# A change to a kernel

A Trainium2 kernel in Tile for eight cores. Each change is traced through the code before it is run; then its result is given, and at the end why.

## The inputs

From the reference program:

~~~python
kernel_name = 'mk_macaron_d1_jaxref_r8_5bdc24'
~~~

The reference program's inputs, by name, type and shape, before any split over the cores:

~~~text
L0_attn_x: bfloat16 [1, 2048, 256]
L0_attn_Wq: bfloat16 [256, 256]
L0_attn_Wk: bfloat16 [256, 256]
L0_attn_Wv: bfloat16 [256, 256]
L0_attn_Wo: bfloat16 [256, 256]
L0_ffn_gate_w: bfloat16 [64, 256]
L0_ffn_w_gate: bfloat16 [64, 96, 256]
L0_ffn_w_up: bfloat16 [64, 96, 256]
L0_ffn_w_down: bfloat16 [64, 256, 96]
~~~

## The kernel

This version passes the check below.

~~~python
import math
import numpy as np
import concourse.bass as bass
from concourse import mybir
F32 = mybir.dt.float32
BF16 = mybir.dt.bfloat16
AF = mybir.ActivationFunctionType
ALU = mybir.AluOpType
GROUPS = [list(range(8))]
S, D, E, F, H, DK = 2048, 256, 64, 96, 16, 16
NCH, CH, OWN = 4, 512, 64
CAP = 2 * S * 8 // E
EPS = 1e-5
def input_shard_spec():
    e = ("core_a", "core_b", "hbm")
    return {
        "L0_ffn_w_gate": (e, None, None),
        "L0_ffn_w_up": (e, None, None),
        "L0_ffn_w_down": (e, None, None),
    }
def kernel(tc, ins, outs):
    nc = tc.nc
    PSUM = bass.MemoryType.PSUM
    x = ins["L0_attn_x"]
    out = outs[0]
    pid_sp = nc.sync.partition_id()
    pid_act = nc.scalar.partition_id()
    ident_np = np.eye(128, dtype=np.float32)
    sel_np = np.zeros((128, 4, 128), np.float32)
    for p in range(128):
        for c in range(4):
            sel_np[32 * c + p // 16, c, p] = 0.25
    low_np = np.zeros((128, 128), np.float32)
    for k in range(128):
        for m in range(128):
            if k % 32 < 8 and m % 32 == k % 32 and k // 32 < m // 32:
                low_np[k, m] = 1.0
    tri_np = np.triu(np.ones((128, 128), np.float32))
    inv = np.exp(-math.log(10000.0) * np.arange(0, DK, 2, dtype=np.float32) / DK).astype(np.float32)
    fr_np = np.arange(S, dtype=np.float32)[:, None] * inv[None, :]
    rope_np = np.concatenate([np.cos(fr_np), -np.sin(fr_np), np.sin(fr_np)], axis=1).astype(np.float32)
    rope_np = np.ascontiguousarray(rope_np.reshape(NCH, 8, OWN, 24))
    ident_d = nc.inline_tensor(ident_np, name="ident_const")
    low_d = nc.inline_tensor(low_np, name="low_const")
    rope_d = nc.inline_tensor(rope_np, name="rope_const")
    sum_np = np.zeros((128, 4, OWN), np.float32)
    for p in range(128):
        for b in range(4):
            sum_np[p, b, 4 * (p % 16) + b] = 1.0
    seltri_d = nc.inline_tensor(np.concatenate([sel_np.reshape(128, 512), tri_np, sum_np.reshape(128, 256)], axis=1), name="seltri_const")
    from contextlib import ExitStack
    with ExitStack() as es:
        cst = es.enter_context(tc.sbuf_pool(name="cst", bufs=1))
        wk = es.enter_context(tc.sbuf_pool(name="wk", bufs=2))
        ps = es.enter_context(tc.tile_pool(name="ps", bufs=1, space=PSUM))
        def mmtile(shape, dtype=F32, name="mm"):
            return ps.tile(shape, dtype, name=name, tag="mm", bufs=7)
        xpair = cst.tile([128, 2, D], BF16, name="xpair")
        for h in range(2):
            (nc.sync, nc.scalar)[h].dma_start(
                out=xpair[64 * h:64 * h + 64],
                in_=x[0].rearrange("(q h r i) d -> h i r q d", q=2, h=2, r=8)[h][:, bass.ds((pid_sp, pid_act)[h], 1), :, :].rearrange("i r q d -> i (r q) d"),
            )
        ident = cst.tile([128, 128], F32, name="ident")
        nc.gpsimd.dma_start(out=ident[:], in_=ident_d[:, :])
        gwn = cst.tile([E, D], BF16, name="gwn")
        nc.scalar.dma_start(out=gwn[:], in_=ins["L0_ffn_gate_w"][:, :])
        wgn = cst.tile([128, 6, D], BF16, name="wgn")
        nc.sync.dma_start(out=wgn[:], in_=ins["L0_ffn_w_gate"].rearrange("e f d -> (e f) d").rearrange("(p j) d -> p j d", j=6))
        wun = cst.tile([128, 6, D], BF16, name="wun")
        nc.scalar.dma_start(out=wun[:], in_=ins["L0_ffn_w_up"].rearrange("e f d -> (e f) d").rearrange("(p j) d -> p j d", j=6))
        low = cst.tile([128, 128], F32, name="low")
        nc.sync.dma_start(out=low[:], in_=low_d[:, :])
        seltri = cst.tile([128, 896], BF16, name="seltri")
        nc.gpsimd.dma_start(out=seltri[:], in_=seltri_d[:, :])
        sel = seltri[:, 0:512].rearrange("p (c m) -> p c m", c=4)
        tri = seltri[:, 512:640]
        summ = seltri[:, 640:896].rearrange("p (b m) -> p b m", b=4)
        wdn = cst.tile([128, 2, 8, F], BF16, name="wdn")
        for k in range(2):
            nc.sync.dma_start(out=wdn[:, k], in_=ins["L0_ffn_w_down"].rearrange("e (k d) f -> k d e f", k=2)[k])
        wan = cst.tile([128, 4, 2, D], BF16, name="wan")
        rope = cst.tile([OWN, NCH, 24], F32, name="rope")
        xown = cst.tile([OWN, NCH, D], BF16, name="xown")
        def late_loads(after):
            ds = [nc.sync.dma_start(
                out=rope[:],
                in_=rope_d[:, :, :, :].rearrange("c r i k -> i r c k")[:, bass.ds(pid_sp, 1), :, :].rearrange("i r c k -> i (r c) k"),
            )]
            ds.append(nc.sync.dma_start(
                out=xown[:],
                in_=x[0].rearrange("(c r i) d -> i r c d", c=NCH, r=8)[:, bass.ds(pid_sp, 1), :, :].rearrange("i r c d -> i (r c) d"),
            ))
            for t, nm in enumerate(["Wq", "Wk", "Wv", "Wo"]):
                ds.append(nc.sync.dma_start(out=wan[:, t], in_=ins["L0_attn_" + nm].rearrange("(k p) d -> p k d", p=128)))
            for d in ds:
                tc.add_manual_dep(d.ins, after.ins.name, mybir.DependencyInfo(mybir.DependencyClass.Sync, mybir.DependencyReason.DATA), reason="loads behind the first exchange")
        identb = cst.tile([128, 128], BF16, name="identb")
        nc.vector.tensor_copy(identb[:], ident[:])
        mhalf = cst.tile([128, 2], F32, name="mhalf")
        nc.vector.memset(mhalf[:], -0.5)
        ones = cst.tile([128, CH], BF16, name="ones")
        nc.vector.memset(ones[:], 1.0)
        gwT = cst.tile([128, 2, E], F32, name="gwT")
        wgT = cst.tile([128, 6, 2, 128], BF16, name="wgT")
        wuT = cst.tile([128, 6, 2, 128], BF16, name="wuT")
        wdT = cst.tile([128, 6, D], BF16, name="wdT")
        wqkvT = cst.tile([128, 2, 3, D], BF16, name="wqkvT")
        woT = cst.tile([128, 2, D], BF16, name="woT")
        xT = {(st, c): cst.tile([128, 8, 2 * OWN], BF16, name=f"xT{st}_{c}") for st in (1, 3) for c in range(NCH)}
        wr1 = cst.tile([128, 8, OWN], BF16, name="wr1")
        nc.vector.memset(wr1[:], 0.0)
        wr3 = [cst.tile([8, 8, OWN], BF16, name=f"wr3_{c}") for c in range(NCH)]
        yr = {(st, c): cst.tile([128, 4, D], BF16, name=f"yr{st}_{c}") for st in (1, 3) for c in range(NCH)}
        qkvT = [cst.tile([128, 3, 8, OWN], BF16, name=f"qkvT{c}") for c in range(NCH)]
        for c in range(NCH):
            nc.vector.memset(qkvT[c][0:64, 2], 0.0)
        cr = [cst.tile([OWN, 8, 32], BF16, name=f"cr{c}") for c in range(NCH)]
        fr = [cst.tile([OWN, 8, D], BF16, name=f"fr{c}") for c in range(NCH)]
        flags = cst.tile([16, 8, 4], BF16, name="flags")
        okay = cst.tile([128, NCH, 8], BF16, name="okay")
        shared = [t[:] for t in [flags, *xT.values(), wr1, *wr3, *yr.values(), *qkvT, *cr, *fr]]
        V = [cst.tile([128, 4, 2, 17], BF16, name=f"V{c}") for c in range(NCH)]
        for c in range(NCH):
            nc.vector.memset(V[c][:, :, :, 16:17], 1.0)
        x1 = cst.tile([OWN, NCH, D], F32, name="x1")
        x2 = cst.tile([OWN, NCH, D], F32, name="x2")
        cp = [0]
        def evac(o, i):
            cp[0] += 1
            if cp[0] % 2:
                nc.vector.tensor_copy(o, i)
            else:
                nc.scalar.copy(o, i)
        def prep_gate():
            p = mmtile([128, 2, E], BF16, "pgw")
            for k in range(2):
                nc.tensor.transpose(p[:, k, :], gwn[:, k * 128:(k + 1) * 128], identb[:E, :E])
            nc.vector.tensor_copy(gwT[:], p[:])
        def prep_gu(which):
            for j0 in range(0, 6, 2):
                for src, dst in (((wgn, wgT), (wun, wuT))[which],):
                    p = mmtile([128, 2, 2, 128], BF16, "pw")
                    for j in range(2):
                        for k in range(2):
                            nc.tensor.transpose(p[:, j, k, :], src[:, j0 + j, k * 128:(k + 1) * 128], identb[:])
                    nc.scalar.copy(dst[:, j0:j0 + 2], p[:])
        def prep_down():
            for j0 in range(0, 6, 2):
                p = mmtile([128, 2, D], BF16, "pd")
                for j in range(2):
                    for k in range(2):
                        v = wdn[:, k].rearrange("d e (a j) -> d e a j", j=6)[:, :, :, j0 + j]
                        nc.tensor.transpose(p[:, j, k * 128:(k + 1) * 128], v, identb[:])
                nc.vector.tensor_copy(wdT[:, j0:j0 + 2], p[:])
        def prep_attn():
            for t in range(4):
                for k in range(2):
                    p = mmtile([128, D], BF16, "pa")
                    for kk in range(2):
                        nc.tensor.transpose(p[:, kk * 128:(kk + 1) * 128], wan[:, t, kk, k * 128:(k + 1) * 128], identb[:])
                    if t == 3:
                        evac(woT[:, k], p[:])
                        yield
                        continue
                    o = wqkvT[:, k, t, :].rearrange("p (j s a) -> p j s a", j=2, s=8)
                    for j in range(2):
                        if t < 2:
                            evac(o[:, j].rearrange("p s (o m) -> p s o m", o=2),
                                 p[:].rearrange("p (s j m o) -> p j s o m", s=8, j=2, o=2)[:, j])
                        else:
                            evac(o[:, j], p[:].rearrange("p (s j a) -> p j s a", s=8, j=2)[:, j])
                    yield
        fast = ExitStack()
        es.enter_context(fast)
        cc = fast.enter_context(tc.collective(replica_groups=GROUPS, shared_outs=shared, sems=4 + 1 + 4 + 4 + 8 + 4 + 4 + 4 + 1, stream="all"))
        free = list(cc.sems)
        slow = []
        def send(*legs):
            if slow:
                with tc.collective(replica_groups=GROUPS, shared_outs=[leg[0] for leg in legs], sems=1, stream="slow") as one:
                    (s0,) = one.sems
                    tot = sum(one.remote_dma_broadcast_einops(dst, src, remote_sem=s0, **{kind: pat}) for dst, src, kind, pat in legs)
                    one.wait_inc(s0, tot, acquire=[leg[0] for leg in legs])
                return None
            s0 = free.pop()
            tot = 0
            for dst, src, kind, pat in legs:
                tot += cc.remote_dma_broadcast_einops(dst, src, remote_sem=s0, **{kind: pat})
            return s0, tot
        def recv(s, *dst):
            if s is None:
                return
            cc.wait_inc(s[0], s[1], acquire=list(dst))
        sx, sw, sy, sq, sc_, sf = {}, {}, {}, {}, {}, {}
        def rstd(mv, n, m):
            ve = wk.tile([128, 2], F32, name="bnve")
            nc.vector.tensor_scalar_add(ve[:n, :m], mv, EPS)
            rs = wk.tile([128, 2], F32, name="bnrs")
            nc.gpsimd.tensor_tensor(rs[:n, :m], ve[:n, :m], mhalf[:n, :m], op=ALU.pow)
            return rs
        def layernorm(src, dst):
            st = wk.tile([OWN, 6], F32, name="bnst")
            nc.vector.bn_stats(st[:], src)
            mv = wk.tile([OWN, 2], F32, name="bnmv")
            nc.vector.bn_aggr(mv[:], st[:])
            rs = rstd(mv[:, 1:2], OWN, 1)
            nc.vector.tensor_scalar(out=dst, in0=src, scalar1=mv[:, 0:1], scalar2=rs[:OWN, 0:1], op0=ALU.subtract, op1=ALU.mult)
        def topk(pl, n, q):
            lg = wk.tile([128, 2, E], F32, name="lg")
            nc.vector.tensor_copy(lg[:n, :q], pl[:])
            m8 = wk.tile([128, 2, 8], F32, name="m8")
            nm = wk.tile([128, 2], F32, name="nm")
            ex = wk.tile([128, 2, E], F32, name="ex")
            sm = wk.tile([128, 2], F32, name="sm")
            rp = wk.tile([128, 2, E], F32, name="rp")
            rc = wk.tile([128, 2], F32, name="rc")
            pr = wk.tile([128, 2, E], F32, name="pr")
            wt = wk.tile([128, 2, E], BF16, name="wt")
            for a in range(q):
                nc.vector.max(m8[:n, a], lg[:n, a])
            nc.vector.tensor_scalar_mul(nm[:n, :q], m8[:n, :q, 0], -1.0)
            for a in range(q):
                nc.scalar.activation(ex[:n, a], lg[:n, a], AF.Exp, bias=nm[:n, a:a + 1], accum_out=sm[:n, a:a + 1])
                nc.vector.match_replace(out=rp[:n, a], in_to_replace=m8[:n, a], in_values=lg[:n, a], imm_value=-3.0e38)
            mk = wk.tile([128, 2, E], F32, name="mk")
            nc.vector.tensor_tensor(mk[:n, :q], lg[:n, :q], rp[:n, :q], op=ALU.is_gt)
            nc.vector.reciprocal(rc[:n, :q], sm[:n, :q])
            for a in range(q):
                nc.vector.tensor_scalar(out=pr[:n, a], in0=ex[:n, a], scalar1=rc[:n, a:a + 1], scalar2=1e-30, op0=ALU.mult, op1=ALU.max)
            nc.vector.tensor_tensor(wt[:n, :q], pr[:n, :q], mk[:n, :q], op=ALU.mult)
            return wt
        wkp1 = cst.tile([128, CH], BF16, name="wkp1")
        xs1 = cst.tile([128, NCH, 2, OWN], BF16, name="xs1")
        def route1_a():
            st = wk.tile([128, 2, 6], F32, name="bnst2")
            mv = wk.tile([128, 2, 2], F32, name="bnmv2")
            for q in range(2):
                nc.vector.bn_stats(st[:, q], xpair[:, q])
            for q in range(2):
                nc.vector.bn_aggr(mv[:, q], st[:, q])
            rs = rstd(mv[:, :, 1], 128, 2)
            for q in range(2):
                xn = wk.tile([128, D], F32, name="xn")
                nc.vector.tensor_scalar(out=xn[:], in0=xpair[:, q], scalar1=mv[:, q, 0:1], scalar2=rs[:, q:q + 1], op0=ALU.subtract, op1=ALU.mult)
                p = mmtile([128, 2, 128], F32, "pxt")
                for k in range(2):
                    nc.tensor.transpose(p[:, k, :], xn[:, k * 128:(k + 1) * 128], ident[:])
                (nc.scalar.copy, nc.vector.tensor_copy)[q](xs1[:, 2 * q:2 * q + 2], p[:].rearrange("p k (c i) -> p c k i", c=2))
                for c in (2 * q, 2 * q + 1):
                    sx[1, c] = send((xT[1, c][:], xs1[:, c].rearrange("p k i -> p (k i)"), "repeat", "R p f -> S p R f"))
                xf = wk.tile([128, 2, 128], F32, name="xf1")
                last = (nc.vector.tensor_copy, nc.scalar.copy)[q](xf[:], p[:])
                if q == 1:
                    late_loads(last)
                yield xf
        def route1_b(xfs, meanwhile):
            pl = mmtile([128, 2, E], F32, "plg")
            for q in range(2):
                for k in range(2):
                    nc.tensor.matmul(pl[:, q], lhsT=xfs[q][:, k, :], rhs=gwT[:, k, :], start=(k == 0), stop=(k == 1))
            wt = topk(pl, 128, 2)
            meanwhile()
            yield
            pw = mmtile([E, 2, 128], BF16, "pwt")
            for q in range(2):
                nc.tensor.transpose(pw[:, q], wt[:, q], identb[:])
            ws = cst.tile([E, NCH, OWN], BF16, name="ws1")
            nc.vector.tensor_copy(ws[:].rearrange("e (q h) i -> e q (h i)", q=2), pw[:])
            sw[1] = send(*[(wr1[32 * c:32 * c + 8], ws[:, c], "rearrange", "R (S e) i -> S e R i") for c in range(NCH)])
        def gate1():
            recv(sw[1], wr1[:])
            wrf = wr1[:].rearrange("e r i -> e (r i)")
            ind = wk.tile([128, CH], BF16, name="ind")
            nc.vector.tensor_single_scalar(ind[:], wrf, 0.0, op=ALU.is_gt)
            cs = wk.tile([128, CH], F32, name="cs")
            nc.vector.tensor_tensor_scan(cs[:], ones[:], ind[:], initial=0.0, op0=ALU.mult, op1=ALU.add)
            pt = mmtile([128, 1], F32, "ptot")
            nc.tensor.matmul(pt[:], lhsT=low[:], rhs=cs[:, CH - 1:CH], start=True, stop=True)
            co = wk.tile([128, 1], F32, name="capoff")
            nc.vector.tensor_scalar(out=co[:], in0=pt[:], scalar1=-1.0, scalar2=float(CAP), op0=ALU.mult, op1=ALU.add)
            nc.vector.scalar_tensor_tensor(out=wkp1[:], in0=cs[:], scalar=co[:], in1=wrf, op0=ALU.is_le, op1=ALU.mult)
        def route3(c):
            xn = wk.tile([OWN, D], F32, name="xn3")
            layernorm(x2[:, c, :], xn[:])
            yield
            p = mmtile([128, 2, OWN], F32, "pxt")
            for k in range(2):
                nc.tensor.transpose(p[:, k, :], xn[:, k * 128:(k + 1) * 128], ident[:OWN, :OWN])
            xs = cst.tile([128, 2 * OWN], BF16, name=f"xs3_{c}")
            nc.scalar.copy(xs[:], p[:].rearrange("p a b -> p (a b)"))
            xf = wk.tile([128, 2, OWN], F32, name="xf")
            nc.vector.tensor_copy(xf[:], p[:])
            sx[3, c] = send((xT[3, c][:], xs[:], "repeat", "R p f -> S p R f"))
            yield
            pl = mmtile([OWN, 1, E], F32, "plg")
            for k in range(2):
                nc.tensor.matmul(pl[:, 0], lhsT=xf[:, k, :], rhs=gwT[:, k, :], start=(k == 0), stop=(k == 1))
            wt = topk(pl, OWN, 1)
            yield
            pw = mmtile([E, OWN], BF16, "pwt")
            nc.tensor.transpose(pw[:], wt[:OWN, 0], identb[:OWN, :OWN])
            ws = cst.tile([E, OWN], BF16, name=f"ws3_{c}")
            nc.vector.tensor_copy(ws[:], pw[:])
            sw[3, c] = send((wr3[c][:], ws[:], "rearrange", "R (S e) i -> S e R i"))
            yield
        cum = {}
        def gate3(c):
            recv(sw[3, c], wr3[c][:])
            wrf = wr3[c][:].rearrange("e r i -> e (r i)")
            ind = wk.tile([8, CH], BF16, name="ind3")
            nc.vector.tensor_single_scalar(ind[:], wrf, 0.0, op=ALU.is_gt)
            cs = wk.tile([8, CH], F32, name="cs3")
            nc.vector.tensor_tensor_scan(cs[:], ones[:8], ind[:], initial=(0.0 if c == 0 else cum[c - 1][:, CH - 1:CH]), op0=ALU.mult, op1=ALU.add)
            cum[c] = cs
            wkp = wk.tile([8, CH], BF16, name="wkp3")
            nc.vector.scalar_tensor_tensor(out=wkp[:], in0=cs[:], scalar=float(CAP), in1=wrf, op0=ALU.is_le, op1=ALU.mult)
            return wkp
        def moe(st, c, silu, late=0):
            wkp = [None]
            def gate():
                if st == 3 and wkp[0] is None and (3, c) in sw:
                    wkp[0] = gate3(c)
            recv(sx[st, c], xT[st, c][:])
            xt = xT[st, c]
            hs = []
            sc = None
            held = []
            def scores():
                gate()
                psc = mmtile([128, CH], F32, "psc")
                if st == 1:
                    nc.tensor.matmul(psc[:], lhsT=sel[:, c], rhs=wkp1[:], start=True, stop=True)
                else:
                    nc.tensor.matmul(psc[:], lhsT=sel[:8, 0], rhs=wkp[0][:], start=True, stop=True)
                t = wk.tile([128, CH], BF16, name="sc")
                nc.scalar.activation(t[:], psc[:], AF.Copy, scale=2.0 if silu else 1.0)
                return t
            def product(j, a, u):
                b = wk.tile([128, CH], BF16, name="hb", bufs=3)
                nc.vector.tensor_tensor(b[:], u[:], sc[:], op=ALU.mult)
                h = wk.tile([128, CH], BF16, name="h", bufs=9)
                (nc.vector if j in ((1, 3, 5) if late else (3, 5)) else nc.gpsimd).tensor_tensor(h[:], a[:], b[:], op=ALU.mult)
                hs.append(h)
            for j in range(6):
                if j == late - 1:
                    gate()
                pg = mmtile([128, CH], F32, "pg")
                pu = mmtile([128, CH], F32, "pu")
                for dst, w in ((pg, wgT), (pu, wuT)):
                    for k in range(2):
                        nc.tensor.matmul(dst[:], lhsT=w[:, j, k, :], rhs=xt[:, :, k * OWN:(k + 1) * OWN], start=(k == 0), stop=(k == 1))
                if j == 0 and not late:
                    sc = scores()
                a = wk.tile([128, CH], BF16, name="ha", bufs=7)
                if silu:
                    nc.scalar.activation(a[:], pg[:], AF.Silu)
                else:
                    th = wk.tile([128, CH], F32, name="th", bufs=2)
                    nc.scalar.activation(th[:], pg[:], AF.Tanh, scale=0.5)
                    nc.vector.scalar_tensor_tensor(out=a[:], in0=th[:], scalar=1.0, in1=pg[:], op0=ALU.add, op1=ALU.mult)
                if j < late:
                    ub = wk.tile([128, CH], BF16, name="hu", bufs=6)
                    nc.scalar.copy(ub[:], pu[:])
                    held.append((j, a, ub))
                    yield
                    if j == late - 1:
                        sc = scores()
                        for one in held:
                            product(*one)
                        yield
                else:
                    product(j, a, pu)
                    yield
            ysend = cst.tile([128, 4, D], BF16, name=f"ysend{c}")
            for q in range(2):
                yp = mmtile([128, 2, D], F32, "yp")
                for j in range(6):
                    hv = hs[j][:].rearrange("p (s a b) -> p b s a", s=8, b=4)
                    for b in range(2):
                        nc.tensor.matmul(yp[:, b, :], lhsT=hv[:, 2 * q + b], rhs=wdT[:, j, :],
                                         start=(j == 0 and b == 0), stop=(j == 5), skip_group_check=True)
                nc.scalar.copy(ysend[:, 2 * q:2 * q + 2], yp[:])
                if q == 0:
                    yield
            sy[st, c] = send((yr[st, c][:], ysend[:], "rearrange", "R (S a) b d -> S (R a) b d"))
            yield
        def reduce_y(st, c, last):
            recv(sy[st, c], yr[st, c][:])
            p = mmtile([OWN, D], F32, "pry")
            for b in range(4):
                nc.tensor.matmul(p[:], lhsT=summ[:, b, :], rhs=yr[st, c][:, b, :], start=(b == 0), stop=(b == 3 and not last))
            return p
        def post1(c):
            p = reduce_y(1, c, True)
            nc.tensor.matmul(p[:], lhsT=identb[:OWN, :OWN], rhs=xown[:, c, :], start=False, stop=True)
            xn = wk.tile([OWN, D], BF16, name="xn2")
            layernorm(p[:], xn[:])
            nc.scalar.copy(x1[:, c, :], p[:])
            yield
            p = mmtile([128, 2, OWN], BF16, "pxt2")
            for k in range(2):
                nc.tensor.transpose(p[:, k, :], xn[:, k * 128:(k + 1) * 128], identb[:OWN, :OWN])
            xt = wk.tile([128, 2, OWN], BF16, name="xt2")
            nc.vector.tensor_copy(xt[:], p[:])
            yield
            pqk = mmtile([OWN, 2 * D], F32, "pqk")
            pv = mmtile([OWN, D], F32, "pv")
            for k in range(2):
                nc.tensor.matmul(pqk[:], lhsT=xt[:, k, :], rhs=wqkvT[:, k, 0:2, :], start=(k == 0), stop=(k == 1))
            for k in range(2):
                nc.tensor.matmul(pv[:], lhsT=xt[:, k, :], rhs=wqkvT[:, k, 2, :], start=(k == 0), stop=(k == 1))
            qb = wk.tile([OWN, 3 * D], BF16, name="qb")
            t1 = wk.tile([OWN, 64, 8], F32, name="t1", bufs=1)
            nc.vector.tensor_tensor(t1[:], pqk[:].rearrange("p (n m) -> p n m", m=8), rope[:, c, 0:8].unsqueeze(1).to_broadcast([OWN, 64, 8]), op=ALU.mult)
            t2 = wk.tile([OWN, 32, 2, 8], F32, name="t2", bufs=1)
            qv = pqk[:].rearrange("p (n o m) -> p n o m", o=2, m=8)
            for o in range(2):
                nc.vector.tensor_tensor(t2[:, :, o, :], qv[:, :, 1 - o, :], rope[:, c, 8 + 8 * o:16 + 8 * o].unsqueeze(1).to_broadcast([OWN, 32, 8]), op=ALU.mult)
            nc.vector.tensor_tensor(qb[:, :2 * D], t1[:].rearrange("p n m -> p (n m)"), t2[:].rearrange("p n o m -> p (n o m)"), op=ALU.add)
            nc.scalar.copy(qb[:, 2 * D:], pv[:])
            yield
            pt = mmtile([128, 6, OWN], BF16, "pqt")
            for t in range(6):
                nc.tensor.transpose(pt[:, t, :], qb[:, t * 128:(t + 1) * 128], identb[:OWN, :OWN])
            qs = cst.tile([128, 2, 3, OWN], BF16, name=f"qs{c}")
            nc.vector.tensor_copy(qs[:].rearrange("p j t i -> p t j i"), pt[:].rearrange("p (t j) i -> p t j i", j=2))
            sq[c] = send(*[(qkvT[c][32 * g:32 * g + 16], qs[:, g % 2], "rearrange", "R (S a) t i -> S a t R i") for g in range(4)])
            yield
            recv(sq[c], qkvT[c][:])
            pvt = mmtile([128, 4, 64], BF16, "pvt")
            vf = qkvT[c][0:64, 2].rearrange("p r i -> p (r i)")
            for b in range(4):
                nc.tensor.transpose(pvt[:, b, :], vf[:, b * 128:(b + 1) * 128], identb[:64, :64])
            nc.vector.tensor_copy(V[c][:, :, :, 0:16], pvt[:].rearrange("p b (j a) -> p b j a", j=2)[:, :, :, 0:16])
            yield
        def attn(c):
            o = ps.tile([128, 4, 2, 17], F32, name="ops", tag="acc", bufs=1)
            qf = qkvT[c][:, 0].rearrange("p r i -> p (r i)")
            blocks = [(kc, kb) for kc in range(c + 1) for kb in range(4)]
            first = [True]
            def av(unit, final):
                for i, (kc, kb, lo, pts) in enumerate(unit):
                    r0 = 0 if lo == 128 else lo // 64
                    for j in range(2):
                        pv4 = pts[j][:].rearrange("p (s a b) -> p b s a", s=8, b=4)
                        for b in range(4):
                            nc.tensor.matmul(o[16 * r0:, b, j, :], lhsT=pv4[:, b, r0:, :], rhs=V[kc][:, kb, j, :],
                                             start=first[0], stop=final and i == 1, skip_group_check=True)
                            first[0] = False
            prev = None
            for u in range(0, len(blocks), 2):
                cur = []
                for n in range(2):
                    kc, kb = blocks[u + n]
                    kf = qkvT[kc][:, 1].rearrange("p r i -> p (r i)")
                    lo = 128 * kb if kc == c else 0
                    sps = []
                    for j in range(2):
                        g = 2 * n + j
                        sp = mmtile([128, CH], F32, "sp")
                        nc.tensor.matmul(sp[:, lo:], lhsT=kf[32 * g:32 * g + 16, kb * 128:(kb + 1) * 128], rhs=qf[32 * g:32 * g + 16, lo:], start=True, stop=True)
                        sps.append(sp)
                    cur.append((kc, kb, lo, sps))
                if prev is not None:
                    av(prev, False)
                unit = []
                for kc, kb, lo, sps in cur:
                    pts = []
                    for j in range(2):
                        pT = wk.tile([128, CH], BF16, name="pT", bufs=9)
                        nc.scalar.activation(pT[:, lo:], sps[j][:, lo:], AF.Exp, scale=0.25)
                        if kc == c:
                            nc.vector.tensor_tensor(pT[:, lo:lo + 128], pT[:, lo:lo + 128], tri, op=ALU.mult)
                            if kb == 1:
                                nc.vector.memset(pT[:, 0:lo], 0.0)
                        pts.append(pT)
                    unit.append((kc, kb, lo, pts))
                prev = unit
                yield
            av(prev, True)
            den = o[:, :, :, 16].rearrange("p b j -> p (b j)")
            clip = wk.tile([128, 8], F32, name="clip")
            nc.vector.tensor_scalar(out=clip[:], in0=den, scalar1=1e-20, scalar2=1e18, op0=ALU.max, op1=ALU.min)
            nc.vector.tensor_tensor(okay[:, c], clip[:], den, op=ALU.is_equal)
            attn_out(c, o)
            yield
        def attn_out(c, o):
            rc = wk.tile([128, 4, 2, 1], F32, name="rcp")
            nc.vector.reciprocal(rc[:], o[:, :, :, 16:17])
            cs = cst.tile([128, 4, 32], BF16, name=f"cs_{c}")
            nc.vector.tensor_tensor(cs[:].rearrange("p b (j a) -> p (b j) a", j=2), o[:].rearrange("p b j a -> p (b j) a")[:, :, 0:16],
                                    rc[:].rearrange("p b j a -> p (b j) a").to_broadcast([128, 8, 16]), op=ALU.mult)
            sc_[c] = send((cr[c][:], cs[:], "rearrange", "R (S a) b d -> S (a b) R d"))
        def verdict():
            p = mmtile([16, 32], F32, "pok")
            nc.tensor.matmul(p[:], lhsT=ones[:, 0:16], rhs=okay[:].rearrange("p c n -> p (c n)"), start=True, stop=True)
            mine = cst.tile([16, 4], BF16, name="mine")
            nc.vector.tensor_reduce(out=mine[:], in_=p[:].rearrange("p (a b) -> p a b", a=4), op=ALU.min, axis=mybir.AxisListType.X)
            got = send((flags[:], mine[:], "repeat", "R p f -> S p R f"))
            yield
            recv(got, flags[:])
            low_ = cst.tile([1, 1], F32, name="lowest")
            nc.vector.tensor_reduce(out=low_[:], in_=flags[0:1].rearrange("p r f -> p (r f)"), op=ALU.min, axis=mybir.AxisListType.X)
            bad = cst.tile([1, 1], mybir.dt.int32, name="bad")
            nc.vector.tensor_single_scalar(bad[:], low_[:], 127.5, op=ALU.is_lt)
            redo.append(nc.values_load(bad[:], min_val=0, max_val=1))
            yield
        redo = []
        def attn_true_max(c):
            o = ps.tile([128, 4, 2, 17], F32, name="ops", tag="acc", bufs=1)
            for b in range(4):
                for j in range(2):
                    q = qkvT[c][32 * j:32 * j + 16, 0].rearrange("p r i -> p (r i)").rearrange("p (n b) -> p b n", b=4)[:, b, :]
                    def scores(kc):
                        sp = mmtile([128, CH], F32, "sp")
                        nc.tensor.matmul(sp[:], lhsT=q, rhs=qkvT[kc][32 * j:32 * j + 16, 1].rearrange("p r i -> p (r i)"), start=True, stop=True)
                        if kc < c:
                            return sp
                        t = wk.tile([128, CH], F32, name="th")
                        nc.vector.tensor_copy(t[:], sp[:])
                        nc.gpsimd.affine_select(out=t[:], in_=t[:], pattern=[[-1, CH]], compare_op=ALU.is_ge, fill=-3.0e38, base=b, channel_multiplier=4)
                        return t
                    mx = wk.tile([128, NCH], F32, name="smx")
                    for kc in range(c + 1):
                        nc.vector.tensor_reduce(out=mx[:, kc:kc + 1], in_=scores(kc)[:], op=ALU.max, axis=mybir.AxisListType.X)
                    nm = wk.tile([128, 1], F32, name="snm")
                    nc.vector.tensor_reduce(out=nm[:], in_=mx[:, :c + 1], op=ALU.max, axis=mybir.AxisListType.X)
                    nc.vector.tensor_scalar_mul(nm[:], nm[:], -0.25)
                    for kc in range(c + 1):
                        pe = wk.tile([128, CH], BF16, name="pT", bufs=9)
                        nc.scalar.activation(pe[:], scores(kc)[:], AF.Exp, scale=0.25, bias=nm[:])
                        pp = mmtile([128, 4, 128], BF16, "spp")
                        for kb in range(4):
                            nc.tensor.transpose(pp[:, kb], pe[:, kb * 128:(kb + 1) * 128], identb[:])
                        pt = wk.tile([128, 4, 128], BF16, name="spt")
                        nc.vector.tensor_copy(pt[:], pp[:])
                        for kb in range(4):
                            nc.tensor.matmul(o[:, b, j, :], lhsT=pt[:, kb], rhs=V[kc][:, kb, j, :],
                                             start=(b == 0 and j == 0 and kc == 0 and kb == 0), stop=(kc == c and kb == 3), skip_group_check=True)
            attn_out(c, o)
        def post2(c):
            recv(sc_[c], cr[c][:])
            p = mmtile([128, 2, OWN], BF16, "pct")
            cf = cr[c][:].rearrange("p r d -> p (r d)")
            for k in range(2):
                nc.tensor.transpose(p[:, k, :], cf[:, k * 128:(k + 1) * 128], identb[:OWN, :OWN])
            ct = wk.tile([128, 2, OWN], BF16, name="ct")
            nc.vector.tensor_copy(ct[:], p[:])
            yield
            po = mmtile([OWN, D], F32, "po")
            for k in range(2):
                nc.tensor.matmul(po[:], lhsT=ct[:, k, :], rhs=woT[:, k, :], start=(k == 0), stop=(k == 1))
            nc.vector.tensor_tensor(x2[:, c, :], po[:], x1[:, c, :], op=ALU.add)
            yield from route3(c)
        def fin(c):
            fo = cst.tile([OWN, D], BF16, name=f"fo{c}")
            p = reduce_y(3, c, False)
            nc.vector.tensor_tensor(fo[:], p[:], x2[:, c, :], op=ALU.add)
            sf[c] = send((fr[c][:], fo[:], "repeat", "R p f -> S p R f"))
            recv(sf[c], fr[c][:])
            nc.sync.dma_start(out=out[0, c * CH:(c + 1) * CH, :].rearrange("(r i) d -> i r d", r=8), in_=fr[c][:])
            yield
        with tc.manual_schedule(engines={mybir.EngineType.PE}):
            ra = route1_a()
            xfs = [next(ra)]
            xfs.append(next(ra))
            next(ra, None)
            prep_gate()
            prep_gu(0)
            rb = route1_b(xfs, lambda: prep_gu(1))
            next(rb)
            m = [moe(1, c, c == 1, 6 if c == 0 else 0) for c in range(NCH)]
            n = [moe(3, c, c == 3, 6 if c == 3 else 2) for c in range(NCH)]
            next(m[0])
            next(m[0])
            next(rb, None)
            prep_down()
            for _ in range(3):
                next(m[0])
            gate1()
            next(m[0])
            next(m[0])
            stages = {"W0": prep_attn()}
            for c in range(NCH):
                stages[f"G{c}"] = stages[f"D{c}"] = m[c]
                stages[f"P{c}"], stages[f"A{c}"], stages[f"Q{c}"] = post1(c), attn(c), post2(c)
                stages[f"g{c}"] = stages[f"d{c}"] = n[c]
                stages[f"F{c}"] = fin(c)
            stages["X0"] = verdict()
            order = (
                "G1 G1 G1 G1 D0 D0 G1 G1 P0 G2 D1 D1 P0 P0 G2 P1 G2 P0 G2 G2 P1 G2 G3 P0 P1 G3 D2 D2 P1 A0 G3 A0 "
                "P1 P2 G3 A0 G3 A1 P2 G3 A1 Q0 P2 Q0 D3 A1 P2 D3 Q0 Q0 A1 P3 Q0 P2 g0 A1 P3 g0 A2 P3 Q1 A2 Q1 P3 "
                "g0 A2 g0 A2 Q1 P3 g0 A2 Q1 g0 A2 g0 Q1 g1 A2 g1 A3 d0 A3 Q2 Q2 g1 A3 g1 A3 g1 A3 g1 A3 g1 A3 Q2 "
                "d0 A3 Q2 g2 A3 g2 Q2 d1 X0 Q3 Q3 d1 F0 Q3 Q3 g2 X0 g2 Q3 g2 g2 g2 g3 g3 g3 g3 g3 g3 g3 F1 d2 d2 "
                "d3 d3 F2 F3 "
            )
            for name in order.split():
                if name == "G1":
                    for _ in range(2):
                        next(stages["W0"], None)
                next(stages[name])
            for name, g in stages.items():
                assert next(g, None) is None, name
        fast.close()
        def all_of(g):
            for _ in g:
                pass
        with tc.If(redo[0] != 0):
            slow.append(True)
            for c in range(NCH):
                attn_true_max(c)
                all_of(post2(c))
            for c in range(NCH):
                all_of(moe(3, c, False))
                all_of(fin(c))
~~~

## The check

Each version is built for the chip and then run in the instruction-level simulator with its race detector on. The run must end, and the outputs must be finite and agree with the reference within bounds. A version can fail by a data race, a semaphore race, a deadlock, NaN or inf, wrong values, a read of memory that it has not written, or a refusal by the build. The simulator fills memory that was never written with NaN and refuses most reads of bytes that still belong to an earlier tile. Tile gives a tile its slot at its first write; tiles of one tag take their slots in the order in which the code first writes them, while other ready work may be reordered; a deadlock over slots is found when the kernel is built. The race detector takes semaphore waits and drains, with what follows from them, as order. Queue order serves between TensorE's matmuls and transposes, except in the row-tile case below; on another engine it does not order a compute instruction's write after an earlier compute instruction's read, whatever the distance. It also counts as data races, when nothing orders them, two engines on one PSUM bank and 32-partition quadrant, reads included; two matmuls from different row tiles of one tiling mode into one bank and quadrant; and two Pool instructions in which different Q7 cores both read or both write the same 16 partitions, the cores being counted from each operand's start partition. A wait on an engine's compute instruction covers its earlier compute instructions. Most reads of SBUF or PSUM bytes last written under another tensor's name are refused, padding included.

## Change 1, to the kernel above

~~~diff
--- before.py
+++ after.py
@@ -10,6 +10,8 @@
 S, D, E, F, H, DK = 2048, 256, 64, 96, 16, 16
 NCH, CH, OWN = 4, 512, 64
 CAP = 2 * S * 8 // E
+SHIFT, QMAX, KMAX = 60.0, 1500.0, 190.0
+DEN_LO, DEN_HI = 1e-33, 1e36
 EPS = 1e-5
 def input_shard_spec():
     e = ("core_a", "core_b", "hbm")
@@ -118,7 +120,10 @@
         cr = [cst.tile([OWN, 8, 32], BF16, name=f"cr{c}") for c in range(NCH)]
         fr = [cst.tile([OWN, 8, D], BF16, name=f"fr{c}") for c in range(NCH)]
         flags = cst.tile([16, 8, 4], BF16, name="flags")
-        okay = cst.tile([128, NCH, 8], BF16, name="okay")
+        okay = cst.tile([128, NCH, 9], BF16, name="okay")
+        nc.vector.memset(okay[:], 1.0)
+        shift = cst.tile([128, 1], F32, name="shift")
+        nc.vector.memset(shift[:], -SHIFT)
         shared = [t[:] for t in [flags, *xT.values(), wr1, *wr3, *yr.values(), *qkvT, *cr, *fr]]
         V = [cst.tile([128, 4, 2, 17], BF16, name=f"V{c}") for c in range(NCH)]
         for c in range(NCH):
@@ -273,7 +278,7 @@
             wrf = wr1[:].rearrange("e r i -> e (r i)")
             ind = wk.tile([128, CH], BF16, name="ind")
             nc.vector.tensor_single_scalar(ind[:], wrf, 0.0, op=ALU.is_gt)
-            cs = wk.tile([128, CH], F32, name="cs")
+            cs = wk.tile([128, CH], F32, name="cs", bufs=1)
             nc.vector.tensor_tensor_scan(cs[:], ones[:], ind[:], initial=0.0, op0=ALU.mult, op1=ALU.add)
             pt = mmtile([128, 1], F32, "ptot")
             nc.tensor.matmul(pt[:], lhsT=low[:], rhs=cs[:, CH - 1:CH], start=True, stop=True)
@@ -392,11 +397,14 @@
                 nc.tensor.matmul(p[:], lhsT=summ[:, b, :], rhs=yr[st, c][:, b, :], start=(b == 0), stop=(b == 3 and not last))
             return p
         def post1(c):
-            p = reduce_y(1, c, True)
-            nc.tensor.matmul(p[:], lhsT=identb[:OWN, :OWN], rhs=xown[:, c, :], start=False, stop=True)
             xn = wk.tile([OWN, D], BF16, name="xn2")
-            layernorm(p[:], xn[:])
-            nc.scalar.copy(x1[:, c, :], p[:])
+            if slow:
+                layernorm(x1[:, c, :], xn[:])
+            else:
+                p = reduce_y(1, c, True)
+                nc.tensor.matmul(p[:], lhsT=identb[:OWN, :OWN], rhs=xown[:, c, :], start=False, stop=True)
+                layernorm(p[:], xn[:])
+                nc.scalar.copy(x1[:, c, :], p[:])
             yield
             p = mmtile([128, 2, OWN], BF16, "pxt2")
             for k in range(2):
@@ -410,6 +418,12 @@
                 nc.tensor.matmul(pqk[:], lhsT=xt[:, k, :], rhs=wqkvT[:, k, 0:2, :], start=(k == 0), stop=(k == 1))
             for k in range(2):
                 nc.tensor.matmul(pv[:], lhsT=xt[:, k, :], rhs=wqkvT[:, k, 2, :], start=(k == 0), stop=(k == 1))
+            gate = identb[:OWN, :OWN]
+            if not slow:
+                sqr = wk.tile([OWN, 2 * D], BF16, name="sqr", bufs=1)
+                nc.scalar.activation(sqr[:], pqk[:], AF.Square)
+                nrm = wk.tile([OWN, 2, H], F32, name="nrm")
+                nc.vector.tensor_reduce(out=nrm[:], in_=sqr[:].rearrange("p (t h a) -> p t h a", t=2, h=H), op=ALU.add, axis=mybir.AxisListType.X)
             qb = wk.tile([OWN, 3 * D], BF16, name="qb")
             t1 = wk.tile([OWN, 64, 8], F32, name="t1", bufs=1)
             nc.vector.tensor_tensor(t1[:], pqk[:].rearrange("p (n m) -> p n m", m=8), rope[:, c, 0:8].unsqueeze(1).to_broadcast([OWN, 64, 8]), op=ALU.mult)
@@ -419,10 +433,21 @@
                 nc.vector.tensor_tensor(t2[:, :, o, :], qv[:, :, 1 - o, :], rope[:, c, 8 + 8 * o:16 + 8 * o].unsqueeze(1).to_broadcast([OWN, 32, 8]), op=ALU.mult)
             nc.vector.tensor_tensor(qb[:, :2 * D], t1[:].rearrange("p n m -> p (n m)"), t2[:].rearrange("p n o m -> p (n o m)"), op=ALU.add)
             nc.scalar.copy(qb[:, 2 * D:], pv[:])
-            yield
-            pt = mmtile([128, 6, OWN], BF16, "pqt")
+            if not slow:
+                top = wk.tile([OWN, 2], F32, name="ntop")
+                nc.vector.tensor_reduce(out=top[:], in_=nrm[:], op=ALU.max, axis=mybir.AxisListType.X)
+                fit = wk.tile([OWN, 1], F32, name="fit")
+                nc.vector.tensor_single_scalar(fit[:], top[:, 0:1], QMAX, op=ALU.is_le)
+                both = wk.tile([OWN, 1], F32, name="both")
+                nc.vector.scalar_tensor_tensor(out=both[:], in0=top[:, 1:2], scalar=KMAX, in1=fit[:], op0=ALU.is_le, op1=ALU.mult)
+                gt = wk.tile([OWN, OWN], BF16, name="gate")
+                nc.vector.tensor_scalar_mul(gt[:], identb[:OWN, :OWN], both[:])
+                nc.vector.tensor_copy(okay[:OWN, c, 8:9], both[:])
+                gate = gt[:]
+            yield
+            pt = mmtile([128, 6, OWN], F32, "pqt")
             for t in range(6):
-                nc.tensor.transpose(pt[:, t, :], qb[:, t * 128:(t + 1) * 128], identb[:OWN, :OWN])
+                nc.tensor.matmul(pt[:, t, :], lhsT=qb[:, t * 128:(t + 1) * 128], rhs=gate if t < 4 else identb[:OWN, :OWN], start=True, stop=True)
             qs = cst.tile([128, 2, 3, OWN], BF16, name=f"qs{c}")
             nc.vector.tensor_copy(qs[:].rearrange("p j t i -> p t j i"), pt[:].rearrange("p (t j) i -> p t j i", j=2))
             sq[c] = send(*[(qkvT[c][32 * g:32 * g + 16], qs[:, g % 2], "rearrange", "R (S a) t i -> S a t R i") for g in range(4)])
@@ -469,7 +494,7 @@
                     pts = []
                     for j in range(2):
                         pT = wk.tile([128, CH], BF16, name="pT", bufs=9)
-                        nc.scalar.activation(pT[:, lo:], sps[j][:, lo:], AF.Exp, scale=0.25)
+                        nc.scalar.activation(pT[:, lo:], sps[j][:, lo:], AF.Exp, scale=0.25, bias=shift[:])
                         if kc == c:
                             nc.vector.tensor_tensor(pT[:, lo:lo + 128], pT[:, lo:lo + 128], tri, op=ALU.mult)
                             if kb == 1:
@@ -481,19 +506,19 @@
             av(prev, True)
             den = o[:, :, :, 16].rearrange("p b j -> p (b j)")
             clip = wk.tile([128, 8], F32, name="clip")
-            nc.vector.tensor_scalar(out=clip[:], in0=den, scalar1=1e-20, scalar2=1e18, op0=ALU.max, op1=ALU.min)
-            nc.vector.tensor_tensor(okay[:, c], clip[:], den, op=ALU.is_equal)
-            attn_out(c, o)
-            yield
-        def attn_out(c, o):
+            nc.vector.tensor_scalar(out=clip[:], in0=den, scalar1=DEN_LO, scalar2=DEN_HI, op0=ALU.max, op1=ALU.min)
+            nc.vector.tensor_tensor(okay[:, c, 0:8], clip[:], den, op=ALU.is_equal)
+            attn_out(c, o, clip)
+            yield
+        def attn_out(c, o, den):
             rc = wk.tile([128, 4, 2, 1], F32, name="rcp")
-            nc.vector.reciprocal(rc[:], o[:, :, :, 16:17])
+            nc.vector.reciprocal(rc[:].rearrange("p b j a -> p (b j a)"), den[:])
             cs = cst.tile([128, 4, 32], BF16, name=f"cs_{c}")
             nc.vector.tensor_tensor(cs[:].rearrange("p b (j a) -> p (b j) a", j=2), o[:].rearrange("p b j a -> p (b j) a")[:, :, 0:16],
                                     rc[:].rearrange("p b j a -> p (b j) a").to_broadcast([128, 8, 16]), op=ALU.mult)
             sc_[c] = send((cr[c][:], cs[:], "rearrange", "R (S a) b d -> S (a b) R d"))
         def verdict():
-            p = mmtile([16, 32], F32, "pok")
+            p = mmtile([16, 36], F32, "pok")
             nc.tensor.matmul(p[:], lhsT=ones[:, 0:16], rhs=okay[:].rearrange("p c n -> p (c n)"), start=True, stop=True)
             mine = cst.tile([16, 4], BF16, name="mine")
             nc.vector.tensor_reduce(out=mine[:], in_=p[:].rearrange("p (a b) -> p a b", a=4), op=ALU.min, axis=mybir.AxisListType.X)
@@ -533,12 +558,14 @@
                         pp = mmtile([128, 4, 128], BF16, "spp")
                         for kb in range(4):
                             nc.tensor.transpose(pp[:, kb], pe[:, kb * 128:(kb + 1) * 128], identb[:])
-                        pt = wk.tile([128, 4, 128], BF16, name="spt")
-                        nc.vector.tensor_copy(pt[:], pp[:])
+                        pt = wk.tile([128, CH], BF16, name="pT", bufs=9)
+                        nc.vector.tensor_copy(pt[:], pp[:].rearrange("p k q -> p (k q)"))
                         for kb in range(4):
-                            nc.tensor.matmul(o[:, b, j, :], lhsT=pt[:, kb], rhs=V[kc][:, kb, j, :],
+                            nc.tensor.matmul(o[:, b, j, :], lhsT=pt[:, kb * 128:(kb + 1) * 128], rhs=V[kc][:, kb, j, :],
                                              start=(b == 0 and j == 0 and kc == 0 and kb == 0), stop=(kc == c and kb == 3), skip_group_check=True)
-            attn_out(c, o)
+            den = wk.tile([128, 8], F32, name="clip")
+            nc.vector.tensor_copy(den[:], o[:, :, :, 16].rearrange("p b j -> p (b j)"))
+            attn_out(c, o, den)
         def post2(c):
             recv(sc_[c], cr[c][:])
             p = mmtile([128, 2, OWN], BF16, "pct")
@@ -609,6 +636,8 @@
         with tc.If(redo[0] != 0):
             slow.append(True)
             for c in range(NCH):
+                all_of(post1(c))
+            for c in range(NCH):
                 attn_true_max(c)
                 all_of(post2(c))
             for c in range(NCH):
~~~

### Trace

1. Hunks, in the diff's order.
 - Constants `SHIFT, QMAX, KMAX, DEN_LO, DEN_HI`.
 - `okay` grows from [128, 4, 8] to [128, 4, 9] BF16 and is set to 1.0; `shift` [128, 1] F32 is set to -60.
 - Tag "cs" in `wk` drops to one buffer.
 - `post1` gets a slow branch that reads `x1`, and the tile `xn2` is made earlier.
 - `sqr`, `nrm` are computed from PSUM `pqk`.
 - `ntop`, `fit`, `both`, `gate` are new `wk` tiles; `okay[:OWN, c, 8:9]` is written; `pqt` becomes F32 and is filled by matmuls.
 - Exp takes `bias=shift[:]`.
 - `attn` clips to new bounds and passes `clip` to `attn_out`; the verdict is 36 columns wide.
 - `attn_true_max` puts `pt` on tag "pT" and makes a "clip" tile.
 - The If block first runs `post1` for four chunks.

2. Does the verdict count still work? `ones[:, 0:16]` times `okay` as [128, 36] gives `p` [16, 36]. `"p (a b) -> p a b", a=4` gives b = 9, and the min goes to `mine` [16, 4], which still matches `flags` [16, 8, 4]. Column 8 is written only on partitions 0..63; 64..127 hold 1.0 from `nc.vector.memset(okay[:], 1.0)`. A good column sums to 128, above 127.5, and 128 is exact in BF16. All 36 columns have a writer before the matmul: columns 0..7 from `attn`, column 8 from `post1`, both advanced before X0. Closed.

3. Can tag "cs" with one buffer deadlock? `name="cs"` in `wk` occurs only in `gate1`, called once; `gate3` uses "cs3" and `attn_out` uses "cs_{c}" in `cst`. There is one tile, so no wait.

4. Does moving `xn = wk.tile(... "xn2")` ahead of `reduce_y` change slots? A tile gets its slot at its first write, which is still the last instruction of `layernorm`. Order is unchanged.

5. The square. `nc.scalar.activation(sqr[:], pqk[:], AF.Square)` reads a 2 KiB bank on ScalarE while VectorE reads it for `t1` and `t2`. The Trainium skill says ScalarE and VectorE reads of one bank and quadrant collide. Tile's bank tracker orders same-bank accesses of two engines within a tensor, and both name `pqk`. No race remains. The output [64, 512] BF16 matches the 512 columns of `pqk`.

6. Is the reduction right? `pqk` columns are 256 of q, then 256 of k. The packed order `(j s a)` keeps each head's 16 columns contiguous, so `"p (t h a)"` with t=2, h=16 gives a=16. `nrm` [64, 2, 16] is F32, so no low-precision sum arises. The max gives `top` [64, 2]. `fit` tests column 0 (q), and `both` tests column 1 (k) times `fit`. Rope is a rotation, so norms taken before it hold after it.

7. New operands. `both[:]` is an F32 [64, 1] pointer scalar; `identb[:OWN, :OWN]` starts at partition 0 as does it. All VectorE inputs here start in quadrant 0. `gt` is BF16, `diag(both)`. All legal, each written by the line above its use.

8. The matmul in place of a transpose. `lhsT=qb[:, t*128:(t+1)*128]` is [64, 128] and `rhs` is [64, 64], so out is [128, 64], equal to the transpose with column i scaled by `both[i]`. `pt` is 6 × 64 × 4 = 1536 bytes, inside one bank. Do six `start=True` matmuls harm each other? The Trainium skill's PSUM page says the first matmul flag clears bits over the bank but not data. Each group is one matmul, so nothing accumulates afterwards. t=0..3 are q and k, t=4, 5 are v, which takes the plain identity. Values are BF16 times 1.0 or 0, exact after the cast into `qs`.

9. Deadlock over PE order? The `pt` matmuls now wait for `gt`, which needs `sqr`, `nrm`, `top` from `pqk`. All come from matmuls earlier on PE. `sqr` has one buffer, released by `nrm`'s reduce, which waits on nothing later. "gate" has two slots: chunk 2's write waits for chunk 0's `pt`, issued in P0's next stage, which precedes P2's third stage in `order`. `pqk` and `pv` release without needing a new "mm" slot. No cycle.

10. Exp range. With the gate, |q||k| ≤ sqrt(1500·190) ≈ 534, so scaled by 0.25 it is ≤ 133.5, and less 60 is 73.5: about 8e31. That is finite in BF16, so `tri` cannot meet inf times 0. The sum of 2048 such terms is about 1.7e35, below 1e36. At the low end row 0 needs a scaled score above about -16 to reach 1e-33; otherwise `okay` is 0 and the redo runs. `shift` has 128 written F32 rows, a legal bias.

11. `attn_out` with `den`. `rc` rearranged to 8 columns takes `clip` in order (b j), matching `den`'s `"p b j -> p (b j)"`. Where clipping did nothing, `clip` equals the denominator. Where it did, the reciprocal is finite and the verdict orders a redo. "clip" has two buffers; `okay` and `rc` read it before it is released.

12. `attn_true_max`. `pe` and `pt` both take tag "pT" with nine slots, same shape and dtype. Each pair is released by its own transposes or matmuls, so nine suffice. `pp` as `"p k q -> p (k q)"` is 512 columns, and the slice `kb*128` picks the same block as before. The tag "spt" vanishes with no reader left.

13. The slow `post1`. `slow.append(True)` runs before the generators start, so the branch reads `x1`, written by every chunk's fast `post1`. `gate` is `identb`. `qs{c}` is remade on its one-buffer tag. The `send` has four legs on one semaphore, `tot` is their sum, and the wait follows them all. `recv(None)` returns. The transpose reads `qkvT[c][0:64, 2]`, whose rows 16..31 and 48..63 keep the setup memset. `shared_outs` here is four slices of one tile; how the builder treats that is not among the printed lines.

14. Do all cores take the same branch? `flags` still gathers each core's `mine`, and `redo` is a minimum over the same set on each. Yes.

15. Space. Removed are 2048 for "cs" and 2048 for "spt". Added are 1024 for `sqr`, 256 for `nrm`, 256 for "gate" and a few 32-byte pads. The total falls.

16. Weighing. No fault was found. The riskiest new access is the slow path's four-leg send into `qkvT[c]`, closed by `one.wait_inc(s0, tot, acquire=[leg[0] for leg in legs])`; next is ScalarE's read of `pqk`, ordered by Tile. The forecast is a pass, with remaining doubt on the sliced shared outputs.

Verdict before the run: it passes the check (chance of passing: 80 in 100).

### Result

The version passed the check.

## Why change 1 passed

A near version produced NaN or inf:

~~~text
concourse.bass_interp.WorkerFailure: Worker process crashed during simulation: 1 (exit code 1), 2 (exit code 1), 3 (exit code 1), 4 (exit code 1), 5 (exit code 1), 7 (exit code 1), 8 (exit code 1)
Worker 1 raised bass_rust.NonfiniteError: dt.float32@sp_876_set:[[512, 128], [1, 512]]_acted has 65536 nonfinite elements, 100%
(The other workers' errors are in this exception's `raised`, and on stderr.)
~~~

From that version to this one (the hunks that bear on the fault; 6 others are left out):

~~~diff
--- before.py
+++ after.py
@@ -11,4 +11,6 @@
 NCH, CH, OWN = 4, 512, 64
 CAP = 2 * S * 8 // E
+SHIFT, QMAX, KMAX = 60.0, 1500.0, 190.0
+DEN_LO, DEN_HI = 1e-33, 1e36
 EPS = 1e-5
 def input_shard_spec():
@@ -119,5 +121,8 @@
         fr = [cst.tile([OWN, 8, D], BF16, name=f"fr{c}") for c in range(NCH)]
         flags = cst.tile([16, 8, 4], BF16, name="flags")
-        okay = cst.tile([128, NCH, 8], BF16, name="okay")
+        okay = cst.tile([128, NCH, 9], BF16, name="okay")
+        nc.vector.memset(okay[:], 1.0)
+        shift = cst.tile([128, 1], F32, name="shift")
+        nc.vector.memset(shift[:], -SHIFT)
         shared = [t[:] for t in [flags, *xT.values(), wr1, *wr3, *yr.values(), *qkvT, *cr, *fr]]
         V = [cst.tile([128, 4, 2, 17], BF16, name=f"V{c}") for c in range(NCH)]
@@ -411,4 +419,10 @@
             for k in range(2):
                 nc.tensor.matmul(pv[:], lhsT=xt[:, k, :], rhs=wqkvT[:, k, 2, :], start=(k == 0), stop=(k == 1))
+            gate = identb[:OWN, :OWN]
+            if not slow:
+                sqr = wk.tile([OWN, 2 * D], BF16, name="sqr", bufs=1)
+                nc.scalar.activation(sqr[:], pqk[:], AF.Square)
+                nrm = wk.tile([OWN, 2, H], F32, name="nrm")
+                nc.vector.tensor_reduce(out=nrm[:], in_=sqr[:].rearrange("p (t h a) -> p t h a", t=2, h=H), op=ALU.add, axis=mybir.AxisListType.X)
             qb = wk.tile([OWN, 3 * D], BF16, name="qb")
             t1 = wk.tile([OWN, 64, 8], F32, name="t1", bufs=1)
@@ -420,8 +434,19 @@
             nc.vector.tensor_tensor(qb[:, :2 * D], t1[:].rearrange("p n m -> p (n m)"), t2[:].rearrange("p n o m -> p (n o m)"), op=ALU.add)
             nc.scalar.copy(qb[:, 2 * D:], pv[:])
-            yield
-            pt = mmtile([128, 6, OWN], BF16, "pqt")
+            if not slow:
+                top = wk.tile([OWN, 2], F32, name="ntop")
+                nc.vector.tensor_reduce(out=top[:], in_=nrm[:], op=ALU.max, axis=mybir.AxisListType.X)
+                fit = wk.tile([OWN, 1], F32, name="fit")
+                nc.vector.tensor_single_scalar(fit[:], top[:, 0:1], QMAX, op=ALU.is_le)
+                both = wk.tile([OWN, 1], F32, name="both")
+                nc.vector.scalar_tensor_tensor(out=both[:], in0=top[:, 1:2], scalar=KMAX, in1=fit[:], op0=ALU.is_le, op1=ALU.mult)
+                gt = wk.tile([OWN, OWN], BF16, name="gate")
+                nc.vector.tensor_scalar_mul(gt[:], identb[:OWN, :OWN], both[:])
+                nc.vector.tensor_copy(okay[:OWN, c, 8:9], both[:])
+                gate = gt[:]
+            yield
+            pt = mmtile([128, 6, OWN], F32, "pqt")
             for t in range(6):
-                nc.tensor.transpose(pt[:, t, :], qb[:, t * 128:(t + 1) * 128], identb[:OWN, :OWN])
+                nc.tensor.matmul(pt[:, t, :], lhsT=qb[:, t * 128:(t + 1) * 128], rhs=gate if t < 4 else identb[:OWN, :OWN], start=True, stop=True)
             qs = cst.tile([128, 2, 3, OWN], BF16, name=f"qs{c}")
             nc.vector.tensor_copy(qs[:].rearrange("p j t i -> p t j i"), pt[:].rearrange("p (t j) i -> p t j i", j=2))
@@ -470,5 +495,5 @@
                     for j in range(2):
                         pT = wk.tile([128, CH], BF16, name="pT", bufs=9)
-                        nc.scalar.activation(pT[:, lo:], sps[j][:, lo:], AF.Exp, scale=0.25, bias=bigt[:])
+                        nc.scalar.activation(pT[:, lo:], sps[j][:, lo:], AF.Exp, scale=0.25, bias=shift[:])
                         if kc == c:
                             nc.vector.tensor_tensor(pT[:, lo:lo + 128], pT[:, lo:lo + 128], tri, op=ALU.mult)
@@ -508,6 +533,4 @@
             yield
         redo = []
-        bigt = cst.tile([128, 1], F32, name='bigt')
-        nc.vector.memset(bigt[:], 200.0)
         def attn_true_max(c):
             o = ps.tile([128, 4, 2, 17], F32, name="ops", tag="acc", bufs=1)
~~~

The easiest break was the fast path's exponential. Its shift is a constant, not the row's maximum, so the code must bound the score itself.

Each token's squared q and k norms are tested against `QMAX` and `KMAX`. `gt` is `identb` scaled by `both`, and the `pt` matmul with `rhs=gate if t < 4` zeroes a failing token's q and k. Cauchy-Schwarz then gives |q·k| ≤ sqrt(1500·190) ≈ 533.9. The argument is at most 0.25·533.9 − 60 ≈ 73.5, and exp of it is about 8e31. Float32 overflows only above about 88.7. 2048 such terms sum to about 1.6e35, under `DEN_HI`. Small rounding leaves ample room.

A zeroed token also clears `okay[:OWN, c, 8:9]`, so `verdict` asks for the redo, where `post1` rebuilds q and k ungated.

The near version added 200 by `bias=bigt[:]`, so every scaled score above about −111 overflows. Its message, 65536 nonfinite elements, is 128 × 512, a whole `sp` tile after activation. That is likely an `attn` tile with `lo` = 0. The verdict would come too late, since the simulator stops at this activation's nonfinite result. `bias=shift[:]` with −60 replaces that line. The deciding rule is arithmetic from the code; the message confirms the overflow, not the bound.

On a chip. No chip run of this version is shown, and a pass in the simulator leaves that open.

The trace in hindsight. Step 10 decided it: its 534, 133.5, 73.5, 8e31 and 1.7e35 recount to 533.9, 133.5, 73.5, about 8e31 and about 1.6e35, all within bounds. Step 13 rested on left-out builder behaviour: it left open `shared_outs` as four slices of one tile. The pass settles that the build accepts those slices. Whether the slow arm was taken is not shown, so its values count as not run. Step 16 ranked the slow send as riskiest, while the near version broke at the exponential that step 10 had closed. No second fault was named.

To carry over. When a softmax change replaces its shift by a constant, compute the largest exponent from the code's own bound on q and k, compare it and the row sum with float32's limit, and find what handles tokens outside the bound.
